# A change to a kernel

A Trainium2 kernel in raw Bass. Each change is traced through the code before it is run; then its result is given, and at the end why.

## The reference

~~~python
import numpy as np
import jax
import jax.numpy as jnp
def _softmax(x, axis=-1):
    return jax.nn.softmax(x, axis=axis)
def _gelu(x):
    return jax.nn.gelu(x, approximate=True)
def _silu(x):
    return jax.nn.silu(x)
def _sigmoid(x):
    return jax.nn.sigmoid(x)
def _layernorm(x, axis=-1, eps=1e-05):
    m = jnp.mean(x, axis=axis, keepdims=True)
    v = jnp.var(x, axis=axis, keepdims=True)
    return (x - m) / jnp.sqrt(v + eps)
def _scatter_add(tgt, idx, src, axis=0):
    return tgt.at[idx].add(src)
def _segment_sum(src, seg, n):
    return jax.ops.segment_sum(src, seg, n)
kernel_name = 'mk_seq_preln_d1_jaxref_r4_d5dede'
def setup_inputs(seed: int=0):
    np.random.seed(seed)
    _w = jnp.asarray
    def _L0_attn_setup():
        import math
        import jax, jax.numpy as jnp
        import numpy as np
        D_MODEL = 256
        N_HEADS = 16
        HEAD_DIM = D_MODEL // N_HEADS
        B, L = (1, 1024)
        def _slopes(n_heads):
            ratio = 2.0 ** (-8.0 / n_heads)
            return jnp.asarray([ratio ** (i + 1) for i in range(n_heads)], dtype=jnp.float32)
        key = jax.random.key(seed)
        ks = jax.random.split(key, 5)
        scale = 1.0 / math.sqrt(D_MODEL)
        return {'x': jax.random.normal(ks[0], (B, L, D_MODEL), dtype=jnp.float32), 'q_w': jax.random.normal(ks[1], (D_MODEL, D_MODEL), dtype=jnp.float32) * scale, 'k_w': jax.random.normal(ks[2], (D_MODEL, D_MODEL), dtype=jnp.float32) * scale, 'v_w': jax.random.normal(ks[3], (D_MODEL, D_MODEL), dtype=jnp.float32) * scale, 'o_w': jax.random.normal(ks[4], (D_MODEL, D_MODEL), dtype=jnp.float32) * scale}
    _L0_attn_in = _L0_attn_setup()
    def _L0_ffn_setup():
        import jax, jax.numpy as jnp
        import numpy as np
        B, S, D, F, E = (8, 256, 256, 1024, 8)
        EPS = 1e-05
        key = jax.random.key(seed)
        ks = jax.random.split(key, 4)
        s = 0.02
        return {'input_features': jax.random.normal(ks[0], (B, S, D), jnp.float32), 'centroids': jax.random.normal(ks[1], (E, D), jnp.float32) * 0.1, 'ln_g': jnp.ones((E, D), jnp.float32), 'ln_b': jnp.zeros((E, D), jnp.float32), 'w1': jax.random.normal(ks[2], (E, D, F), jnp.float32) * s, 'b1': jnp.zeros((E, F), jnp.float32), 'w2': jax.random.normal(ks[3], (E, F, D), jnp.float32) * s, 'b2': jnp.zeros((E, D), jnp.float32)}
    _L0_ffn_in = _L0_ffn_setup()
    _d = {'L0_attn_x': _L0_attn_in['x'], 'L0_attn_q_w': _L0_attn_in['q_w'], 'L0_attn_k_w': _L0_attn_in['k_w'], 'L0_attn_v_w': _L0_attn_in['v_w'], 'L0_attn_o_w': _L0_attn_in['o_w'], 'L0_ffn_centroids': _L0_ffn_in['centroids'], 'L0_ffn_ln_g': _L0_ffn_in['ln_g'], 'L0_ffn_ln_b': _L0_ffn_in['ln_b'], 'L0_ffn_w1': _L0_ffn_in['w1'], 'L0_ffn_b1': _L0_ffn_in['b1'], 'L0_ffn_w2': _L0_ffn_in['w2'], 'L0_ffn_b2': _L0_ffn_in['b2']}
    _x0 = _d['L0_attn_x']
    _d['L0_attn_x'] = jax.random.normal(jax.random.fold_in(jax.random.key(seed), 1), (4, 1024, 256), dtype=_x0.dtype)
    del _x0
    return _d
def reference(L0_attn_x, L0_attn_q_w, L0_attn_k_w, L0_attn_v_w, L0_attn_o_w, L0_ffn_centroids, L0_ffn_ln_g, L0_ffn_ln_b, L0_ffn_w1, L0_ffn_b1, L0_ffn_w2, L0_ffn_b2):
    def _L0_attn_ref(x, q_w, k_w, v_w, o_w):
        import math
        import jax, jax.numpy as jnp
        import numpy as np
        D_MODEL = 256
        N_HEADS = 16
        HEAD_DIM = D_MODEL // N_HEADS
        B, L = (1, 1024)
        def _slopes(n_heads):
            ratio = 2.0 ** (-8.0 / n_heads)
            return jnp.asarray([ratio ** (i + 1) for i in range(n_heads)], dtype=jnp.float32)
        b, l, _ = x.shape
        def proj(w):
            return (x @ w).reshape(b, l, N_HEADS, HEAD_DIM).transpose(0, 2, 1, 3)
        q, k, v = (proj(q_w), proj(k_w), proj(v_w))
        scale = math.sqrt(HEAD_DIM)
        scores = jnp.einsum('bhid,bhjd->bhij', q, k) / scale
        pos = jnp.arange(l)
        distance = jnp.abs(pos[None, :] - pos[:, None]).astype(jnp.float32)
        alibi = -distance[None, :, :] * _slopes(N_HEADS)[:, None, None]
        scores = scores + alibi[None]
        causal = pos[None, :] <= pos[:, None]
        scores = jnp.where(causal[None, None], scores, -jnp.inf)
        attn = jax.nn.softmax(scores, axis=-1)
        out = jnp.einsum('bhij,bhjd->bhid', attn, v)
        out = out.transpose(0, 2, 1, 3).reshape(b, l, D_MODEL)
        return out @ o_w
    def _L0_ffn_ref(input_features, centroids, ln_g, ln_b, w1, b1, w2, b2):
        import jax, jax.numpy as jnp
        import numpy as np
        B, S, D, F, E = (8, 256, 256, 1024, 8)
        EPS = 1e-05
        x = input_features.reshape(-1, D)
        aff = jax.lax.stop_gradient(x @ centroids.T)
        eid = jnp.argmax(aff, axis=-1)
        alpha = jax.nn.sigmoid(jnp.sum(x * centroids[eid], axis=-1, keepdims=True))
        mu = jnp.mean(x, axis=-1, keepdims=True)
        var = jnp.mean((x - mu) ** 2, axis=-1, keepdims=True)
        xn = (x - mu) * jax.lax.rsqrt(var + EPS)
        xln = xn * ln_g[eid] + ln_b[eid]
        onehot = jax.nn.one_hot(eid, E, dtype=x.dtype)
        ffn = jnp.zeros_like(x)
        for e in range(E):
            h = jax.nn.relu(xln @ w1[e] + b1[e])
            ffn = ffn + onehot[:, e:e + 1] * (h @ w2[e] + b2[e])
        out = x + alpha * ffn
        return out.reshape(input_features.shape)
    x = L0_attn_x
    x = x + _L0_attn_ref(_layernorm(x, axis=-1), L0_attn_q_w, L0_attn_k_w, L0_attn_v_w, L0_attn_o_w)
    x = x + _L0_ffn_ref(_layernorm(x, axis=-1), L0_ffn_centroids, L0_ffn_ln_g, L0_ffn_ln_b, L0_ffn_w1, L0_ffn_b1, L0_ffn_w2, L0_ffn_b2)
    return x
_drawn_inputs = setup_inputs
def setup_inputs(seed=0):
    import zlib
    import numpy as np
    out = dict(_drawn_inputs(seed))
    spreads = {'L0_ffn_ln_g': (1.0, 0.6),
     'L0_ffn_ln_b': (0.0, 0.8),
     'L0_ffn_b1': (0.0, 0.41),
     'L0_ffn_b2': (0.0, 0.1)}
    factors = {}
    for name, (base, spread) in spreads.items():
        noise = np.random.default_rng([zlib.crc32(name.encode()), seed]).standard_normal(out[name].shape)
        drawn = base * np.exp(spread * noise) if base else spread * noise
        out[name] = jnp.asarray(drawn.astype(out[name].dtype))
    for name, factor in factors.items():
        out[name] = (out[name] * factor).astype(out[name].dtype)
    return out
~~~

## The kernel

This version passes the check below. Parts that the changes do not touch are left out, as marked.

~~~python
from contextlib import ExitStack
import concourse.bass as bass
from concourse import mybir
P = 128
B, L, D = 4, 1024, 256
H, HD = 16, 16
G = 4
HG = H // G
NG = B * G
KT = L // P
HALF = L // 2
F, E = 1024, 8
DC, FC = D // P, F // P
TOK = B * L
T = TOK // P
CH = TOK // HALF
TC = HALF // P
# ... lines 18 to 21 left out
PK = 2 * D + 1
EPS = 1e-5
TABS = E * (FC + 3 * DC)
LOW = -3.0e38
UNROLL = 3
KS, KE = 99, 102
# ... lines 28 to 33 left out
STEPS = [(0, k) for k in range(4)] + [(1, k) for k in range(8)]
NS = len(STEPS)
CHUNKS = [(3, 0), (1, 0), (2, 0), (0, 0),
          (6, 1), (5, 1), (7, 0), (7, 1), (6, 0), (5, 0), (4, 0), (4, 1)]
def first_col(s):
    half, kt = STEPS[s]
    return max(kt * P - half * HALF, 0)
# ... lines 41 to 51 left out
def ring_jobs():
    yield "maxima", 0, 0
    for n in range(NG):
        one, two, three = (chunk_in(n, stage) for stage in range(3))
        is_last = n == NG - 1
        for s in range(NS):
# ... lines 58 to 62 left out
            if s == 1 and two is not None:
                yield "proj", two, 1
            if s == OUT_TURN[1] and n > 0:
                yield "out", n - 1, 1
            if s == 5 and three is not None:
                yield "rank", three, 0
            if s == 6 and not is_last:
                yield "maxima", n + 1, 0
            if s in (7, 9) and one is not None:
# ... lines 72 to 74 left out
            if s in (9, 10) and two is not None:
                yield "yt", two, s - 9
            if s == 10 and is_last:
                yield "at", CH - 2, 0
            if s == 11:
                if one is not None:
                    yield "proj", one, 0
                if two is not None:
                    yield "aff", two, 0
                if is_last:
# ... lines 85 to 101 left out
def ring_table():
    banks, before, had = {}, {}, {}
    tail = None
    for i, job in enumerate(ring_jobs()):
        if job == ("proj", CH - 2, 0):
            tail = i
        if tail is None:
# ... lines 109 to 111 left out
        before[job] = had.get(banks[job], ("exp", 0, 0))
        had[banks[job]] = job
    return banks, before
RING_BANK, RING_BEFORE = ring_table()
def score_bank(n, s, h):
    if n == 0:
        return h % 2 if s < 3 else h
    return RING_BANK["chunk", n, (s, h)]
def on_diagonal(s):
    half, kt = STEPS[s]
    return kt // 4 == half
# ... lines 123 to 129 stand in the diff
    def sem(name):
        return ctx.enter_context(nc.semaphore(name))
    with ctx:
        qk_dram = nc.dram_tensor("qk_parts", [2, 3, B * D, L], BF16).ap()
        pk_dram = nc.dram_tensor("packed_tokens", [TOK, PK], F32).ap()
        list_dram = nc.dram_tensor("expert_lists", [LISTS, 1], I32).ap()
# ... lines 136 to 142 stand in the diff
        wos = sb("wos", [P, DC, D], F32)
        tok_id = sb("tok_id", [P, T], I32)
        cst = sb("cst", [P, 96], F32)
        no_tok = sb("no_tok", [P, LISTS // P], I32)
        tabs = sb("tabs", [P, P], F32)
        tabT = sb("tabT", [P, TABS], F32)
        b2r = sb("b2r", [P, E * D], F32)
        neg_half = sb("neg_half", [P, TC], F32)
        rec = sb("rec", [P, TC, HG], F32)
        mx = sb("mx", [P, 4, HG, TC], F32)
        nm = sb("nm", [P, 2, HG * TC], F32)
        mparts = sb("mparts", [P, 3, HG * TC], BF16)
        mrows = sb("mrows", [3 * HG * TC, 2, P], BF16)
# ... lines 156 to 169 left out
        mv = sb("mv", [P, 2, TC, 2], F32)
        var = sb("var", [P, 2, TC], F32)
        rstd = sb("rstd", [P, 2, TC], F32)
        small = sb("small", [P, 2, 6, TC], F32)
        ids_g = [sb(f"ids_g{u}", [P, 1], I32) for u in range(UNROLL)]
        ids_s = [sb(f"ids_s{u}", [P, 1], I32) for u in range(UNROLL)]
        alph = sb("alph", [P, UNROLL, 3], F32)
# ... lines 177 to 193 left out
        q_aug, k_aug, v_grp, probs = [], [], [], []
        for u in range(UNROLL):
            v, p0 = carve(p0, [2, HG, HALF], BF16)
            q_aug.append(v)
            v, p0 = carve(p0, [HG, L], BF16)
            k_aug.append(v)
        x_in, a0 = carve(p0, [2, TC, D])
        xn, a0 = carve(a0, [2, TC, D])
        xnT, a0 = carve(a0, [2, DC, HALF])
        p1 = p0
        for u in range(UNROLL):
            v, p1 = carve(p1, [HG, HALF])
            probs.append(v)
        assert a0 <= p1
        for u in range(UNROLL):
            v, p1 = carve(p1, [KT, HG, 32])
            v_grp.append(v)
        o_sb, p1 = carve(p1, [2, HALF])
        ao, c0 = carve(p1, [2, KT, D])
        parts, a0 = carve(p1, [2, 4, 3 * HALF], BF16)
        resid, a0 = carve(a0, [2, HALF])
        xr, c0 = carve(c0, [2, TC, D])
        aoT, c0 = carve(c0, [DC, HALF])
        ys, c0 = carve(c0, [TC, D])
        yT, c0 = carve(c0, [DC, HALF])
        pks, c0 = carve(c0, [2, TC, PK])
        w1s, w2_at = carve(0, [E, DC * F])
        w2s, d0 = carve(w2_at, [E, FC * D])
        gat, d0 = carve(d0, [UNROLL, PK])
        eT, d0 = carve(d0, [UNROLL, DC, P])
        hs, d0 = carve(d0, [F])
        hT, d0 = carve(d0, [FC, P])
# ... lines 226 to 232 stand in the diff
        tab_ready, tab_sb = sem("tab_ready"), sem("tab_sb")
        lists_clear = sem("lists_clear")
        x_got = [sem(f"x_got{f}") for f in range(2)]
        stats = sem("stats")
        var_s = sem("var_s")
        rstd_s = sem("rstd_s")
# ... lines 239 to 249 left out
        aug_in = [sem(f"aug_in{u}") for u in range(UNROLL)]
        vg_s = sem("vg_s")
        s_ready = sem("s_ready")
        max_s = sem("max_s")
        comb_s = sem("comb_s")
        mneg_s = sem("mneg_s")
        mparts_s = sem("mparts_s")
        mt_ready = sem("mt_ready")
        mt_sb = sem("mt_sb")
# ... lines 259 to 264 stand in the diff
        rec_s = sem("rec_s")
        ao_s = sem("ao_s")
        xr_in = [sem(f"xr_in{f}") for f in range(2)]
        w1_in, w2_in = sem("w1_in"), sem("w2_in")
        at_ready = sem("at_ready")
        at_sb = sem("at_sb")
# ... lines 271 to 273 left out
        stats_c, rstd_c, small_s = sem("stats_c"), sem("rstd_c"), sem("small_s")
        y_s = sem("y_s")
        pk_s = sem("pk_s")
        pick_chain, pick_s = sem("pick_chain"), sem("pick_s")
        yt_ready, yt_sb = sem("yt_ready"), sem("yt_sb")
# ... lines 279 to 284 left out
        pk_out = [sem(f"pk_out{f}") for f in range(2)]
# ... lines 286 to 290 left out
        idg_in = [sem(f"idg_in{u}") for u in range(UNROLL)]
        ids_in = [sem(f"ids_in{u}") for u in range(UNROLL)]
        gat_in = [sem(f"gat_in{u}") for u in range(UNROLL)]
# ... lines 294 to 302 left out
        out_s = [sem(f"out_s{u}") for u in range(UNROLL)]
# ... lines 304 to 307 left out
        def after(eng, s, value):
            if not (isinstance(value, int) and value <= 0):
                eng.wait_ge(s, value)
        def wait_apart(eng, s, value):
            after(eng, s, value)
            if not isinstance(value, int):
                eng.sem_inc(apart, 1)
        def chunks_of(eng, body):
            body(0, 0, False)
            body(0, 1, False)
            with eng.Fori(1, B - 1) as b:
# ... lines 319 to 322 left out
        def groups_of(body):
            for n in range(NG):
                body(n, n % UNROLL)
        def tiles_of(eng, body):
            for u in range(UNROLL):
                body(u, u, 0)
            with eng.Fori(1, TILES // UNROLL - 1) as it:
                for u in range(UNROLL):
# ... lines 331 to 356 stand in the diff
            def load_x(b, f):
                src = x_rows[bass.ds(b * L + f * HALF, HALF), :].rearrange("(t p) d -> p t d", p=P)
                sp.dma_start(x_in[:, f], src).then_inc(x_got[f], 16)
            load_x(0, 0)
            sp.dma_start(identF[:, :], ident).then_inc(weights_in, 16)
            for i, w in enumerate((wq, wk, wv)):
                sp.dma_start(wqkv[:, i], w.rearrange("(c p) n -> p c n", p=P)).then_inc(weights_in, 16)
            load_x(0, 1)
            for at, t in ((0, b1), (E * FC, ln_g), (E * (FC + DC), ln_b), (E * (FC + 2 * DC), cent)):
                rows = t.rearrange("e (c p) -> (e c) p", p=P)
                sp.dma_start(tabs[at:at + rows.shape[0], :], rows).then_inc(weights_in, 16)
# ... lines 368 to 374 stand in the diff
            b2row = b2.rearrange("(o e) d -> o (e d)", o=1)
            sp.dma_start(b2r[:, :], b2row.broadcast_to([P, E * D])).then_inc(const_in, 16)
            for u in range(UNROLL):
                sp.dma_start(q_aug[u][96:KS], ones.rearrange("r (f h t) -> r f h t", f=2, h=HG)).then_inc(const_in, 16)
                sp.dma_start(k_aug[u][KS:KE], ones.rearrange("r (h t) -> r h t", h=HG)).then_inc(const_in, 16)
            sp.wait_ge(fill, 1)
            sp.dma_start(list_dram.rearrange("(p c) o -> p (c o)", p=P), no_tok[:, :]).then_inc(lists_clear, 16)
            def load_group(n, u):
                for r, (a, c) in enumerate(zip(QPART, KPART)):
                    rows = slice(16 * r, 16 * r + 16)
                    q_src = qk_dram[0, a, bass.ds(n * 64, 64), :]
                    sp.dma_start(q_aug[u][rows], q_src.rearrange("(h d) (f t) -> d f h t", h=HG, f=2)
                                 ).then_inc(aug_in[u], 16)
                    k_src = qk_dram[1, c, bass.ds(n * 64, 64), :]
                    sp.dma_start(k_aug[u][rows], k_src.rearrange("(h d) t -> d h t", h=HG)
                                 ).then_inc(aug_in[u], 16)
                sp.dma_start(k_aug[u][96:99], alibi[bass.ds(n * 3, 3)]).then_inc(aug_in[u], 16)
            def chunk(b, f, last):
# ... lines 393 to 395 left out
                for i in range(4):
                    sp.wait_ge(part3_s, 8 * b + 4 * f + i + 1)
                    dst = qk_dram[i // 2, :, bass.ds(b * D + (i % 2) * P, P), f * HALF:(f + 1) * HALF]
# ... lines 399 to 408 left out
            def put_maxima(n, u, half):
                sp.wait_ge(mt_sb, 2 * n + half + 1)
                for a in range(3):
                    dst = q_aug[u][KS + a:KS + a + 1, half].rearrange("o h (t q) -> o (h t) q", q=P)
                    sp.dma_start(dst, mrows[16 * a:16 * a + 16, half, :]).then_inc(m_in[half], 16)
            def load_rows(j):
                after(sp, pk_s, j - 1)
                sp.dma_start(xr[:, j % 2], x_rows[j * HALF:(j + 1) * HALF, :].rearrange("(t p) d -> p t d", p=P)
                             ).then_inc(xr_in[j % 2], 16)
            def store_packed(j):
                sp.wait_ge(pk_s, j + 1)
                sp.wait_ge(score_s, j + 1)
                sp.dma_start(pk_rows[j], pks[:, j % 2]).then_inc(pk_out[j % 2], 16)
# ... lines 422 to 424 left out
            def load_w2(e):
                sp.dma_start(w2s[:, e].rearrange("p (c d) -> p c d", d=D),
                             w2[e].rearrange("(c p) d -> p c d", p=P)).then_inc(w2_in, 16)
            def group(n, u):
                one, three = chunk_in(n, 0), chunk_in(n, 2)
                put_maxima(n, u, 1)
                if one is not None:
# ... lines 432 to 458 left out
            sp.wait_ge(pv_s, NS * NG)
# ... lines 460 to 465 left out
            for f in range(2):
                sp.wait_ge(pk_out[f], 16 * CH // 2)
# ... lines 468 to 482 left out
            for u in range(UNROLL):
                sp.wait_ge(out_s[u], 16 * (TILES // UNROLL))
        @block.gpsimd
        def _(pool):
            pool.memset(neg_half[:, :], -0.5)
            pool.memset(no_tok[:, :], NO_TOKEN).then_inc(fill, 1)
# ... lines 489 to 491 left out
            for u in range(UNROLL):
                last = pool.memset(v_grp[u], 1.0)
            last.then_inc(fill, 1)
            def inv_std(f, k, s_stats, s_var, s_rstd):
                wait_apart(pool, s_stats, 2 * k)
                pool.tensor_scalar(var[:, f], mv[:, f, :, 1], EPS, None, ALU.add).then_inc(s_var, 1)
                pool.wait_ge(s_var, k)
                pool.tensor_tensor(rstd[:, f], var[:, f], neg_half[:, :], ALU.pow).then_inc(s_rstd, 1)
            inv_std(0, 1, stats, var_s, rstd_s)
            def chunk(b, f, last):
                if not last:
                    inv_std(1 - f, 2 * b + f + 2, stats, var_s, rstd_s)
                for i in range(4):
                    k = 8 * b + 4 * f + i + 1
                    pool.wait_ge(part2_s, k)
                    pool.tensor_tensor(parts[:, f, i, 2 * HALF:], resid[:, i % 2], parts[:, f, i, HALF:2 * HALF],
                                       ALU.subtract).then_inc(part3_s, 1)
            chunks_of(pool, chunk)
            def maxima_parts(n, half):
                k = 2 * n + half
                src = mx[:, 3 * half].rearrange("p h t -> p (h t)")
                v = nm[:, 0]
                r = nm[:, 1]
                if half == 0:
                    pool.wait_ge(max_s, 48 * n + 16)
                else:
                    pool.wait_ge(comb_s, n + 1)
                after(pool, mt_ready, k)
                pool.tensor_scalar(v, src, -1.0, None, ALU.mult).then_inc(mneg_s, 1)
                after(pool, mneg_s, 4 * k + 1)
                pool.tensor_copy(mparts[:, 0], v).then_inc(mneg_s, 1)
                after(pool, mneg_s, 4 * k + 2)
                pool.tensor_tensor(r, v, mparts[:, 0], ALU.subtract).then_inc(mneg_s, 1)
                after(pool, mneg_s, 4 * k + 3)
                pool.tensor_copy(mparts[:, 1], r).then_inc(mneg_s, 1)
                after(pool, mneg_s, 4 * k + 4)
                pool.tensor_tensor(mparts[:, 2], r, mparts[:, 1], ALU.subtract).then_inc(mparts_s, 1)
            def group_values(n, u):
                src = va[:, bass.ds(n * KT * 64, KT * 64)].rearrange("p (k h d) -> p k h d", k=KT, h=HG)
                pool.tensor_copy(v_grp[u][:, :, :, 0:HD], src).then_inc(vg_s, 1)
            pool.wait_ge(v_sb, 2 * CH)
            group_values(0, 0)
            maxima_parts(0, 0)
            maxima_parts(0, 1)
            pool.wait_ge(lists_clear, 16)
            links = [0]
            def link(ins):
                links[0] += 1
                ins.then_inc(pool_chain, 1)
                pool.wait_ge(pool_chain, links[0])
            def deviations(j):
                f = j % 2
                pool.wait_ge(stats_c, 2 * j + 2)
                link(pool.tensor_scalar(small[:, f, 0], mv[:, f, :, 1], EPS, None, ALU.add))
                pool.tensor_tensor(rstd[:, f], small[:, f, 0], neg_half[:, :], ALU.pow).then_inc(rstd_c, 1)
            def second_norm(j):
                f = j % 2
                pool.wait_ge(rstd_c, j + 1)
                link(pool.tensor_tensor(small[:, f, 1], rstd[:, f], rstd[:, f], ALU.mult))
                link(pool.tensor_tensor(small[:, f, 2], small[:, f, 1], mv[:, f, :, 1], ALU.mult))
                link(pool.tensor_scalar(small[:, f, 2], small[:, f, 2], EPS, None, ALU.add))
                pool.tensor_tensor(small[:, f, 3], small[:, f, 2], neg_half[:, :], ALU.pow)
                pool.tensor_scalar(small[:, f, 4], rstd[:, f], 1.0, None, ALU.add)
                pool.tensor_tensor(small[:, f, 5], rstd[:, f], mv[:, f, :, 0], ALU.mult).then_inc(small_s, 1)
            def count_experts(j):
                f = j % 2
                pool.wait_ge(pick_s, j + 1)
                link(pool.tensor_tensor(halves[:, 0:2], ohB[:, f, 0:2], ohB[:, f, 2:4], ALU.add))
                link(pool.tensor_tensor(halves[:, 2], halves[:, 0], halves[:, 1], ALU.add))
                pool.tensor_tensor(cumB[:, 1 - f], cumB[:, f], halves[:, 2], ALU.add).then_inc(oh_s, 1)
            def put_slots(j):
                f = j % 2
                pool.wait_ge(rank_sb, j + 1)
                after(pool, ids_out[f], 16 * TC * (j // 2))
                link(pool.tensor_tensor(places[:, :, :], ranks[:, f], ohB[:, f], ALU.mult))
                link(pool.tensor_tensor(places[:, :, 0:4], places[:, :, 0:4], places[:, :, 4:8], ALU.add))
# ... lines 568 to 598 stand in the diff
            count_experts(CH - 3)
            deviations(CH - 2)
            second_norm(CH - 2)
            put_slots(CH - 3)
            deviations(CH - 1)
            second_norm(CH - 1)
            put_ids(CH - 3)
            for j in (CH - 2, CH - 1):
                count_experts(j)
                put_slots(j)
                put_ids(j)
# ... lines 610 to 620 left out
            for u in range(UNROLL):
                gather(u, 1)
            def tile(k, u, it):
                wait_apart(pool, yo_s, k + 1)
                if not (isinstance(k, int) and k + UNROLL >= TILES):
                    gather(u, it + 2)
                wait_apart(pool, ids_in[u], 16 * it + 16)
                pool.indirect_dma_start(
                    out=out_rows, out_offset=bass.IndirectOffsetOnAxis(ap=ids_s[u][:, 0:1], axis=0),
                    in_=yo[:, u, D:2 * D], in_offset=None,
# ... lines 631 to 633 left out
        def _(act):
# ... lines 635 to 641 left out
            def chunk(b, f, last):
                for i in range(4):
                    act.wait_ge(qk_ready, 8 * b + 4 * f + i + 1)
                    after(act, parts_out[f], 64 * b)
                    act.activation(parts[:, f, i, 0:HALF], ps[:, 2 + i, :], ACT.Copy,
                                   scale=HD ** -0.5 if i < 2 else 1.0).then_inc(part1_s, 1)
                if not last:
                    copy_xt(2 * b + f + 2, 1 - f)
                for w in range(2):
                    act.wait_ge(v_ready, 4 * b + 2 * f + w + 1)
                    dst = va[:, bass.ds(b * G * KT * 64, G * KT * 64)].rearrange("p (g k c) -> p k g c", g=G, k=KT)
                    k0 = 4 * f + 2 * w
                    for k in range(2):
                        last_copy = act.copy(dst[:, k0 + k],
                                             ps[:, 6 + w, k * D:(k + 1) * D].rearrange("p (g c) -> p g c", g=G))
# ... lines 657 to 663 left out
            def copy_o(n, half):
                act.wait_ge(pv_s, 12 * n + (12 if half else 4))
# ... lines 666 to 670 left out
            def copy_yt(j, c):
                act.wait_ge(yt_ready, 2 * j + c + 1)
# ... lines 673 to 682 left out
            def group(n, u):
                one, two, three = (chunk_in(n, stage) for stage in range(3))
                for s in range(NS):
# ... lines 686 to 700 left out
                    for p in range(2):
# ... lines 702 to 704 left out
                        act.activation(probs[s % 3][:, 2 * p:2 * p + 2, c:], ps[:, 2 * p:2 * p + 2, c:],
                                       ACT.Exp).then_inc(exp_s, 1)
# ... lines 707 to 731 left out
            def tile(k, u, it):
                e = expert_of(k)
                act.wait_ge(gat_in[u], 16 * it + 16)
                act.activation(alph[:, u, 0:1], gat[:, u, 2 * D:2 * D + 1], ACT.Exp, scale=-1.0).then_inc(alph_s, 1)
                act.wait_ge(ht_ready, 2 * k + 1)
                for c in range(4):
                    last = act.activation(hT[:, c], ps[:, 3, c * P:(c + 1) * P], ACT.Relu,
                                          bias=tabT[:, bass.ds(e * FC + c, 1)])
                last.then_inc(ht_act, 1)
# ... lines 741 to 745 left out
        def _(dve):
            def norm_stats(src, f, k, s_stats):
                for t in range(TC):
                    last = dve.bn_stats(st6[:, f, t], src[:, f, t])
                last.then_inc(s_stats, 1)
                wait_apart(dve, s_stats, 2 * k - 1)
                for t in range(TC):
                    last = dve.bn_aggr(mv[:, f, t], st6[:, f, t])
                last.then_inc(s_stats, 1)
            def normalise(dst, src, f, k, s_rstd, s_out):
                dve.wait_ge(s_rstd, k)
                for t in range(TC):
                    last = dve.tensor_scalar(dst(t), src[:, f, t], mv[:, f, t, 0:1], rstd[:, f, t:t + 1],
                                             ALU.subtract, ALU.mult)
                last.then_inc(s_out, 1)
# ... lines 761 to 783 left out
            def attention_out(n, half):
# ... lines 785 to 788 left out
                dve.tensor_tensor(dst, out_view(n, half)[:, :, :, 0:HD], rec[:, :, :].unsqueeze(3).broadcast_to([P, TC, HG, HD]),
                                  ALU.mult).then_inc(ao_s, 1)
# ... lines 791 to 802 left out
            def chunk(b, f, last):
                if not last:
                    layer_norm(b + f, 1 - f, 2 * b + f + 2)
                for i in range(4):
# ... lines 807 to 813 left out
                    dve.scalar_tensor_tensor(out=resid[:, i % 2], in0=ps[:, 2 + i, :],
                                             scalar=HD ** -0.5 if i < 2 else 1.0, in1=p1,
                                             op0=ALU.mult, op1=ALU.subtract).then_inc(resid_s, 1)
# ... lines 817 to 821 left out
            dve.wait_ge(fill, 2)
            for f in range(2):
                dve.wait_ge(parts_out[f], 64 * B)
            def residual(j, w):
# ... lines 826 to 828 left out
                rows = xr[:, f, 2 * w:2 * w + 2].rearrange("p t d -> p (t d)")
                dve.tensor_tensor(rows, ps[:, RING_BANK["proj", j, w], :], rows, ALU.add).then_inc(x1_s, 1)
            def row_stats(j):
                f = j % 2
                dve.wait_ge(x1_s, 2 * j + 2)
                for t in range(TC):
                    last = dve.bn_stats(st6[:, f, t], xr[:, f, t])
                last.then_inc(stats_c, 1)
            def row_means(j):
                f = j % 2
                dve.wait_ge(stats_c, 2 * j + 1)
                for t in range(TC):
                    last = dve.bn_aggr(mv[:, f, t], st6[:, f, t])
                last.then_inc(stats_c, 1)
            def pick(j, i):
# ... lines 844 to 849 left out
                elif i == 1:
                    dve.wait_ge(score_s, j + 1)
                    dve.tensor_tensor(rt[:, 0], affs[:, f], top.unsqueeze(2).broadcast_to([P, TC, E]),
                                      ALU.is_ge).then_inc(pick_chain, 1)
                elif i == 2:
                    dve.wait_ge(pick_chain, 3 * j + 1)
                    prefer = cst[:, 0:E].unsqueeze(1).broadcast_to([P, TC, E])
                    dve.tensor_tensor(rt[:, 1], rt[:, 0], prefer, ALU.mult).then_inc(pick_chain, 1)
# ... lines 858 to 865 left out
            def group(n, u):
                two, three = chunk_in(n, 1), chunk_in(n, 2)
# ... lines 868 to 893 left out
            def link(ins):
                links[0] += 1
                ins.then_inc(dve_chain, 1)
# ... lines 897 to 944 left out
            def scale_shift(k, u):
                e = expert_of(k)
                dve.wait_ge(et_ready, k + 1)
                for c in range(DC):
                    last = dve.tensor_scalar(eT[:, u, c], ps[:, 0, c * P:(c + 1) * P],
                                             tabT[:, bass.ds(e * DC + (E * FC + c), 1)],
                                             tabT[:, bass.ds(e * DC + (E * (FC + DC) + c), 1)], ALU.mult, ALU.add)
                last.then_inc(et_sb, 1)
# ... lines 953 to 955 left out
            def tile(k, u, it):
# ... lines 957 to 959 left out
                for c in range(4, FC):
                    last = dve.tensor_scalar(hT[:, c], ps[:, 4, (c - 4) * P:(c - 3) * P],
                                             tabT[:, bass.ds(e * FC + c, 1)], 0.0, ALU.add, ALU.max)
                last.then_inc(ht_dve, 1)
# ... lines 964 to 976 left out
                dve.scalar_tensor_tensor(out=yo[:, u, D:2 * D], in0=yo[:, u, 0:D], scalar=alph[:, u, 2:3],
                                         in1=gat[:, u, D:2 * D], op0=ALU.mult, op1=ALU.add).then_inc(yo_s, 1)
# ... lines 979 to 983 left out
        def _(pe):
# ... lines 985 to 987 left out
            def turn(k, f):
                pe.wait_ge(xn_s, k)
                for c in range(DC):
                    for t in range(TC):
                        last = transpose(ps[:, c, t * P:(t + 1) * P], xn[:, f, t, c * P:(c + 1) * P])
                    last.then_inc(xt_ready, 1)
# ... lines 994 to 997 left out
            def ring_free(*job):
                assert next(in_order) == job, job
                kind, n, at = RING_BEFORE[job]
                if kind == "exp":
                    if job[0] in ("chunk", "maxima"):
                        return
                    pe.wait_ge(exp_s, 24 * NG)
# ... lines 1005 to 1020 left out
            def score_chunk(n, u, s, h):
# ... lines 1022 to 1025 left out
                else:
                    after(pe, max_s, k - 3 if s > 3 else k - 1)
                pe.matmul(ps[:, score_bank(n, s, h), 0:chunk_cols(s)],
                          q_aug[u][0:KS, t // 4, h, (t % 4) * P:(t % 4 + 1) * P],
                          k_aug[u][0:KS, h, c * HALF:c * HALF + chunk_cols(s)],
                          start=True, stop=True).then_inc(s_ready, 1)
            def chunk(b, f, last):
                k = 2 * b + f + 1
                pe.wait_ge(xt_sb, 2 * k)
                for i in range(4):
                    m = (i % 2) * P
                    after(pe, resid_s, 8 * b + 4 * f + i - 3)
                    for c in range(DC):
                        mm = pe.matmul(ps[:, 2 + i, :], wqkv[:, i // 2, c, m:m + P],
                                       xnT[:, f, c], start=(c == 0), stop=(c == DC - 1))
                        if c == DC - 1:
                            mm.then_inc(qk_ready, 1)
                        if last:
                            if i == c == 0:
                                pe.wait_ge(const_in, 16 * CONSTS)
                                pe.wait_ge(aug_in[0], 16 * AUG_DMAS)
                            score_chunk(0, 0, i // 2, (2 * i + c) % HG)
                if not last:
                    turn(k + 1, 1 - f)
                for w in range(2):
                    after(pe, v_sb, 4 * b + 2 * f + w - 1)
                    for t in range(2):
                        for c in range(DC):
                            at = (2 * w + t) * P
                            mm = pe.matmul(ps[:, 6 + w, t * D:(t + 1) * D], xnT[:, f, c, at:at + P],
                                           wqkv[:, 2, c, :], start=(c == 0), stop=(c == DC - 1))
                        if t == 1:
                            mm.then_inc(v_ready, 1)
                        if last:
                            score_chunk(0, 0, 2, 2 * w + t)
            chunks_of(pe, chunk)
            def turn_maxima(n, half):
# ... lines 1063 to 1065 left out
                bank = RING_BANK["maxima", n, half]
                pe.transpose(ps[0:48, bank, 0:P // 2].bitcast(BF16), mparts.rearrange("p a c -> p (a c)"),
                             identB[:, :]).then_inc(mt_ready, 1)
            def exp_scores(n, u, s, p):
                half, kt = STEPS[s]
                c = first_col(s)
# ... lines 1072 to 1080 stand in the diff
                c = first_col(s)
                if s == 0:
# ... lines 1083 to 1089 stand in the diff
                mm.then_inc(pv_s, 1)
            def turn_output(n, half):
                pe.wait_ge(o_sb_s, 2 * n + half + 1)
                ring_free("out", n, half)
                bank = RING_BANK["out", n, half]
                for t in range(TC):
                    mm = transpose(ps[:, bank, t * P:(t + 1) * P], o_sb[:, half, t * P:(t + 1) * P])
                mm.then_inc(ot_ready, 1)
            pe.wait_ge(resid_s, 4 * CH)
            pe.wait_ge(v_sb, 2 * CH)
            for s in range(3, NS):
                for h in range(HG):
# ... lines 1102 to 1104 left out
            def turn_attention(j, c):
                b, half = j // 2, j % 2
                pe.wait_ge(ao_s, 2 * (G * b + G - 1) + half + 1)
                ring_free("at", j, c)
                bank = RING_BANK["at", j, c]
                for t in range(TC):
                    mm = transpose(ps[:, bank, t * P:(t + 1) * P], ao[:, b % 2, half * TC + t, c * P:(c + 1) * P])
                mm.then_inc(at_ready, 1)
            def project(j, w):
# ... lines 1114 to 1116 left out
                for t in range(2):
                    at = (2 * w + t) * P
                    for c in range(DC):
                        mm = pe.matmul(ps[:, bank, t * D:(t + 1) * D], aoT[:, c, at:at + P], wos[:, c, :],
                                       start=(c == 0), stop=(c == DC - 1))
                mm.then_inc(proj_ready, 1)
            def turn_y(j, c):
                pe.wait_ge(y_s, j + 1)
                ring_free("yt", j, c)
                bank = RING_BANK["yt", j, c]
                for t in range(TC):
                    mm = transpose(ps[:, bank, t * P:(t + 1) * P], ys[:, t, c * P:(c + 1) * P])
                mm.then_inc(yt_ready, 1)
            cent_at = E * (FC + 2 * DC)
            centT = tabT[:, cent_at:cent_at + E * DC].rearrange("p (e c) -> p c e", c=DC)
            def affinity(j):
# ... lines 1133 to 1135 left out
                for t in range(TC):
                    for c in range(DC):
                        mm = pe.matmul(ps[:, bank, t * E:(t + 1) * E], yT[:, c, t * P:(t + 1) * P], centT[:, c, :],
                                       start=(c == 0), stop=(c == DC - 1))
                mm.then_inc(aff_ready, 1)
# ... lines 1141 to 1156 left out
            def group(n, u):
                nxt = (u + 1) % UNROLL
                is_last = n == NG - 1
                one, two, three = (chunk_in(n, stage) for stage in range(3))
                for s in range(NS):
                    if s == 0:
                        pe.wait_ge(m_in[0], 48 * n + 48)
                        if not is_last:
                            pe.wait_ge(aug_in[nxt], 16 * AUG_DMAS * ((n + 1) // UNROLL + 1))
# ... lines 1166 to 1204 left out
            pe.wait_ge(max_s, 4 * NS)
# ... lines 1206 to 1227 left out
            def turn_tokens(k, u, rounds):
                pe.wait_ge(gat_in[u], 16 * rounds)
                after(pe, et_sb, k)
                for c in range(DC):
                    mm = transpose(ps[:, 0, c * P:(c + 1) * P], gat[:, u, c * P:(c + 1) * P])
                mm.then_inc(et_ready, 1)
            w1_cols = w1s.rearrange("p e f -> p (e f)")
            w2_cols = w2s.rearrange("p e f -> p (e f)")
            def up(k, u):
                e = expert_of(k)
                pe.wait_ge(et_sb, k + 1)
                for half in range(2):
                    for c in range(DC):
                        mm = pe.matmul(ps[:, 1 + half, :], eT[:, u, c],
                                       w1_cols[:, bass.ds(e * (DC * F) + (c * F + half * HALF), HALF)],
                                       start=(c == 0), stop=(c == DC - 1))
                    mm.then_inc(h_ready, 1)
            def turn_hidden(k):
                for half, s in ((0, h_act), (1, h_dve)):
                    pe.wait_ge(s, k + 1)
                    for c in range(4):
                        at = half * HALF + c * P
                        mm = transpose(ps[:, 3 + half, c * P:(c + 1) * P], hs[:, at:at + P])
                    mm.then_inc(ht_ready, 1)
            def down(k, u, left, it):
                e = expert_of(k)
                for half, s in ((0, ht_act), (1, ht_dve)):
                    pe.wait_ge(s, k + 1)
                    for c in range(4 * half, 4 * half + 4):
                        mm = pe.matmul(ps[:, 5 + u, 0:D], hT[:, c], w2_cols[:, bass.ds(e * (FC * D) + c * D, D)],
                                       start=(c == 0), stop=(c == FC - 1))
                    if half == 0 and left >= 2:
                        turn_tokens(k + 2, (u + 2) % UNROLL, it + 1 if u == 0 else it + 2)
                mm.then_inc(ye_ready, 1)
            def tile(k, u, it):
                left = TILES - 1 - k if isinstance(k, int) else TILES
                turn_hidden(k)
                if left >= 1:
                    up(k + 1, (u + 1) % UNROLL)
# ... lines 1267 to 1269 left out
            up(0, 0)
            turn_tokens(1, 1, 1)
            pe.wait_ge(w2_in, 16 * E)
            tiles_of(pe, tile)
def shape_constants():
    import numpy as np
# ... lines 1276 to 1282 stand in the diff
    rest = slope[:, None] * np.arange(L, dtype=np.float32)[None, :]
    parts = []
    for _ in range(3):
        part = rest.astype(bf16)
        parts.append(part)
        rest = rest - part.astype(np.float32)
    alibi = np.stack(parts).reshape(3, G, HG, L).transpose(1, 0, 2, 3).reshape(G * 3, HG, L)
    alibi = np.ascontiguousarray(np.tile(alibi, (B, 1, 1)))
    tokens = np.ascontiguousarray(np.arange(TOK, dtype=np.int32).reshape(T, P).T)
    row = np.zeros(96, np.float32)
    row[0:E] = E - np.arange(E)
    row[E:2 * E] = LIST * np.arange(E)
# ... lines 1295 to 1301 stand in the diff
def kernel(**inputs):
    import numpy as _np
    import concourse.bacc as _bacc
    from concourse import mybir as _mybir
    from concourse.bass_utils import run_bass_kernel_spmd as _run
    nc = _bacc.Bacc("TRN2", target_bir_lowering=False, num_devices=1)
# ... lines 1308 to 1313 left out
    args.append(nc.dram_tensor("out_0_dram", (B, L, D), _mybir.dt.float32, kind="ExternalOutput").ap())
# ... lines 1315 to 1317 left out
~~~

## The check

Each version is built for the chip and then run in the instruction-level simulator with its race detector on. The run must end, and the outputs must be finite and agree with the reference within bounds. A version can fail by a data race, a semaphore race, a deadlock, NaN or inf, wrong values, a read of memory that it has not written, or a refusal by the build. The simulator fills memory that was never written with NaN and refuses most reads of bytes that still belong to an earlier tile.

## Change 1, to the kernel above

~~~diff
--- before.py
+++ after.py
@@ -123,7 +123,7 @@
 OUT_AT = (OUT_TURN[0] + 1, OUT_TURN[1] + 1)
 DIAG = [s for s in range(NS) if on_diagonal(s)]
 def layer_kernel(nc, x, wq, wk, wv, wo, cent, ln_g, ln_b, w1, b1, w2, b2,
-                 ident, identh, before, later, mask, alibi, ones, tokens, consts, out):
+                 ident, identh, before, mask, alibi, ones, tokens, consts, out):
     ctx = ExitStack()
     def sb(name, shape, dt):
         return ctx.enter_context(nc.sbuf_tensor(name, shape, dt))
@@ -136,7 +136,6 @@
         identF = sb("identF", [P, P], F32)
         identB = sb("identB", [P, P], BF16)
         beforeB = sb("beforeB", [P, P], BF16)
-        laterB = sb("laterB", [P, P], BF16)
         onesB = sb("onesB", [P, P], BF16)
         maskF = sb("maskF", [P, HALF], F32)
         wqkv = sb("wqkv", [P, 3, DC, D], F32)
@@ -226,7 +225,7 @@
         yo, d0 = carve(d0, [UNROLL, 2 * D])
         ps = ctx.enter_context(nc.psum_tensor("ps", [P, 8, HALF], F32))
         weights_in = sem("weights_in")
-        CONSTS = 14
+        CONSTS = 13
         const_in = sem("const_in")
         apart = sem("apart")
         fill = sem("fill")
@@ -259,6 +258,7 @@
         m_in = [sem(f"m_in{h}") for h in range(2)]
         st_ready = sem("st_ready")
         exp_s = sem("exp_s")
+        causal_s = sem("causal_s")
         pv_s = sem("pv_s")
         o_sb_s = sem("o_sb_s")
         ot_ready = sem("ot_ready")
@@ -331,26 +331,32 @@
                     body(it * UNROLL + u, u, it)
             for u in range(UNROLL):
                 body(TILES - UNROLL + u, u, TILES // UNROLL - 1)
-        def make_y(eng, j):
+        def make_y(eng, j, rows=range(TC)):
             f = j % 2
-            eng.wait_ge(rstd_c, j + 1)
-            after(eng, yt_ready, 2 * j)
-            after(eng, pk_s, j)
-            for t in range(TC):
-                last = eng.tensor_scalar(ys[:, t], xr[:, f, t], mv[:, f, t, 0:1], rstd[:, f, t:t + 1],
-                                         ALU.subtract, ALU.mult)
-            last.then_inc(y_s, 1)
-        def pack(eng, j):
+            if 0 in rows:
+                eng.wait_ge(rstd_c, j + 1)
+                after(eng, yt_ready, 2 * j)
+                after(eng, pk_s, j)
+            for t in rows:
+                ins = eng.tensor_scalar(ys[:, t], xr[:, f, t], mv[:, f, t, 0:1], rstd[:, f, t:t + 1],
+                                        ALU.subtract, ALU.mult)
+                if t == TC - 1:
+                    ins.then_inc(y_s, 1)
+        def pack(eng, j, pieces=range(2 * TC)):
             f = j % 2
-            eng.wait_ge(y_s, j + 1)
-            eng.wait_ge(small_s, j + 1)
-            after(eng, pk_out[f], 16 * (j // 2))
-            for t in range(TC):
-                eng.tensor_scalar(pks[:, f, t, 0:D], ys[:, t], small[:, f, 3, t:t + 1], None, ALU.mult)
-            for t in range(TC):
-                last = eng.tensor_scalar(pks[:, f, t, D:2 * D], xr[:, f, t], small[:, f, 4, t:t + 1],
-                                         small[:, f, 5, t:t + 1], ALU.mult, ALU.subtract)
-            last.then_inc(pk_s, 1)
+            if 0 in pieces:
+                eng.wait_ge(y_s, j + 1)
+                eng.wait_ge(small_s, j + 1)
+                after(eng, pk_out[f], 16 * (j // 2))
+            for piece in pieces:
+                t = piece % TC
+                if piece < TC:
+                    eng.tensor_scalar(pks[:, f, t, 0:D], ys[:, t], small[:, f, 3, t:t + 1], None, ALU.mult)
+                else:
+                    ins = eng.tensor_scalar(pks[:, f, t, D:2 * D], xr[:, f, t], small[:, f, 4, t:t + 1],
+                                            small[:, f, 5, t:t + 1], ALU.mult, ALU.subtract)
+                    if t == TC - 1:
+                        ins.then_inc(pk_s, 1)
         block = ctx.enter_context(nc.Block())
         @block.sync
         def _(sp):
@@ -368,7 +374,6 @@
             sp.dma_start(wos[:, :, :], wo.rearrange("(c p) n -> p c n", p=P)).then_inc(const_in, 16)
             sp.dma_start(identB[:, :], identh).then_inc(const_in, 16)
             sp.dma_start(beforeB[:, :], before).then_inc(const_in, 16)
-            sp.dma_start(laterB[:, :], later).then_inc(const_in, 16)
             sp.dma_start(maskF[:, :], mask).then_inc(const_in, 16)
             sp.dma_start(tok_id[:, :], tokens).then_inc(const_in, 16)
             sp.dma_start(cst[:, :], consts).then_inc(const_in, 16)
@@ -568,31 +573,57 @@
                 link(pool.tensor_tensor(places[:, :, 0:2], places[:, :, 0:2], places[:, :, 2:4], ALU.add))
                 link(pool.tensor_tensor(places[:, :, 0], places[:, :, 0], places[:, :, 1], ALU.add))
                 pool.tensor_copy(slot[:, f], places[:, :, 0]).then_inc(slot_s, 1)
-            def put_ids(j):
+            def put_ids(j, rows=range(TC)):
                 pool.wait_ge(slot_s, j + 1)
-                for t in range(TC):
+                for t in rows:
                     pool.indirect_dma_start(
                         out=list_dram, out_offset=bass.IndirectOffsetOnAxis(ap=slot[:, j % 2, t:t + 1], axis=0),
                         in_=tok_id[:, j * TC + t:j * TC + t + 1], in_offset=None,
                         bounds_check=LISTS - 1, oob_is_err=False).then_inc(ids_out[j % 2], 16)
+            def select_causal(n, s):
+                c = first_col(s)
+                block_cols = probs[s % 3][:, :, c:c + P]
+                pool.wait_ge(exp_s, 24 * n + 2 * s + 2)
+                pool.affine_select(out=block_cols, in_=block_cols, pattern=[[0, HG], [1, P]], compare_op=ALU.is_ge,
+                                   fill=0.0, base=0, channel_multiplier=-1).then_inc(causal_s, 1)
             def group(n, u):
                 is_last = n == NG - 1
                 two, three = chunk_in(n, 1), chunk_in(n, 2)
-                if not is_last:
-                    after(pool, pv_s, 12 * n)
-                    group_values(n + 1, (u + 1) % UNROLL)
-                if three is not None:
-                    count_experts(three)
-                if not is_last:
-                    maxima_parts(n + 1, 0)
-                if two is not None:
-                    deviations(two)
-                    make_y(pool, two)
-                    second_norm(two)
-                    pack(pool, two)
-                if three is not None:
-                    put_slots(three)
-                    put_ids(three)
+                packing = three
+                for s in range(NS):
+                    if s in DIAG:
+                        select_causal(n, s)
+                    if s in (0, 1) and packing is not None:
+                        pack(pool, packing, (6 + s,))
+                    if s == 2 and not is_last:
+                        after(pool, pv_s, 12 * n)
+                        group_values(n + 1, (u + 1) % UNROLL)
+                    if s == 3 and three is not None:
+                        count_experts(three)
+                    if s == 4 and not is_last:
+                        maxima_parts(n + 1, 0)
+                    if two is not None:
+                        if s == 4:
+                            deviations(two)
+                            make_y(pool, two, (0,))
+                        if s == 5:
+                            make_y(pool, two, (1, 2))
+                        if s == 6:
+                            make_y(pool, two, (3,))
+                            second_norm(two)
+                        if s == 7:
+                            pack(pool, two, (0, 1))
+                        if s in (8, 9):
+                            pack(pool, two, (s - 6,))
+                        if s in (10, 11):
+                            pack(pool, two, (s - 6,))
+                    if three is not None:
+                        if s == 6:
+                            put_slots(three)
+                        if s == 7:
+                            put_ids(three, (0, 1))
+                        if s in (8, 9):
+                            put_ids(three, (s - 6,))
                 if not is_last:
                     maxima_parts(n + 1, 1)
             groups_of(group)
@@ -1072,9 +1103,7 @@
                 after(pe, exp_s, 24 * n + 2 * s + p - 1)
                 for h in (2 * p, 2 * p + 1):
                     mm = pe.matmul(ps[:, h, c:], k_aug[u][0:KE, h, kt * P:(kt + 1) * P],
-                                   q_aug[u][0:KE, half, h, c:], start=True, stop=s not in DIAG)
-                    if s in DIAG:
-                        mm = pe.matmul(ps[:, h, c:c + P], identB[:, :], laterB[:, :], start=False, stop=True)
+                                   q_aug[u][0:KE, half, h, c:], start=True, stop=True)
                 mm.then_inc(st_ready, 1)
             def values(n, u, s):
                 half, kt = STEPS[s]
@@ -1083,7 +1112,10 @@
                     pe.wait_ge(vg_s, n + 1)
                 if s in (0, 4):
                     after(pe, o_sb_s, 2 * n + half)
-                pe.wait_ge(exp_s, 24 * n + 2 * s + 2)
+                if s in DIAG:
+                    pe.wait_ge(causal_s, len(DIAG) * n + DIAG.index(s) + 1)
+                else:
+                    pe.wait_ge(exp_s, 24 * n + 2 * s + 2)
                 for h in range(HG):
                     mm = pe.matmul(ps[32 * h:32 * h + 32, 6, c:], v_grp[u][:, kt, h, :], probs[s % 3][:, h, c:],
                                    start=(kt == 0), stop=(s in (3, NS - 1)))
@@ -1276,7 +1308,6 @@
     bf16 = mybir.dt.np(BF16)
     eye = np.eye(P, dtype=np.float32)
     before = np.triu(np.ones((P, P), np.float32), 1).astype(bf16)
-    later = np.tril(np.full((P, P), LOW, np.float32), -1).astype(bf16)
     mask = np.zeros((P, HALF), np.float32)
     mask[:, HALF - P:] = np.triu(np.full((P, P), LOW, np.float32), 1)
     slope = np.array([2.0 ** (-8.0 / H * (i + 1)) for i in range(H)], np.float32)
@@ -1295,7 +1326,7 @@
     row[16:16 + T] = P * np.arange(T)
     row[48:48 + TILES] = np.arange(TILES)
     consts = np.ascontiguousarray(np.broadcast_to(row, (P, 96)))
-    return {"ident": eye, "identh": eye.astype(bf16), "before": before, "later": later, "mask": mask,
+    return {"ident": eye, "identh": eye.astype(bf16), "before": before, "mask": mask,
             "alibi": alibi, "ones": np.ones((3, HG * L), bf16), "tokens": tokens, "consts": consts}
 _INS = ["L0_attn_x", "L0_attn_q_w", "L0_attn_k_w", "L0_attn_v_w", "L0_attn_o_w", "L0_ffn_centroids",
         "L0_ffn_ln_g", "L0_ffn_ln_b", "L0_ffn_w1", "L0_ffn_b1", "L0_ffn_w2", "L0_ffn_b2"]
~~~

### Trace

1. The diff, in order.
 - The `later` argument, the `laterB` tile and its load go; `CONSTS` goes from 14 to 13.
 - New semaphore `causal_s`.
 - `make_y` and `pack` take a subset of rows or pieces. `y_s` rises only with row 3, `pk_s` only with piece 7.
 - `put_ids` takes rows; `select_causal` is new on Pool, over `probs`.
 - Pool's `group` becomes a loop over the 12 steps.
 - `exp_scores` drops the identity matmul of `laterB`.
 - `values` waits on `causal_s` at diagonal steps.
 - `shape_constants` drops "later".

2. Does 13 agree with the loads? SP's `const_in` loads are `wos`, `identB`, `beforeB`, `maskF`, `tok_id`, `cst` and `b2r`: seven. Two for each of three `u` add six. That is 13, so `16 * CONSTS` = 208 is met exactly. The printed dictionary and signature lose the same name; the argument assembly at 1308-1313 is left out.

3. Which side does the select keep? In `exp_scores` the stationary operand is `k_aug` and the moving one `q_aug`, so partition p is a key and the column a query. The pattern `[[0, HG], [1, P]]` with multiplier -1 gives query - key; `is_ge` keeps query >= key. The removed `later` held LOW where row > column, which is key > query. The same half is dropped. `c:c + P` is the block: half 0 has c = 0, 128, 256, 384 for s = 0..3, half 1 the same for s = 8..11. So `DIAG` has 8 entries, [0,1,2,3,8,9,10,11]. `probs` is in SBUF, which Pool can access.

4. Is select ordered against Exp and the value matmul? It waits for `24 * n + 2 * s + 2`, both Exp halves of step s. `values` waits for `8n + index + 1`: n=0, s=0 gives 1; n=0, s=8 gives 5; n=15, s=11 gives 128. Pool issues 8 increments per group in the same order. Reuse of `probs[s % 3]` by Exp three steps later depends on a wait inside 686-704, left out. A wait on `pv_s` there would cover the select too, because `values` follows it.

5. Can Exp now overflow before the select? The exponent is score + slope*key - max. Head 0 has slope 2^-0.5 = 0.707, and a masked entry with key - query = 127 gets 89.8 plus the difference between its score and the row maximum. float32 exp overflows near 88.7. `maskF` suggests a causal maximum, but the DVE lines using it (761-783) are left out. Some infinities in the discarded triangle are therefore likely. The select writes `fill=0.0` by choice rather than by multiplication, so no infinity should reach the value matmul. Whether an intermediate infinity alone fails is a remaining risk.

6. Does the interleaving on Pool close a cycle? `group_values(n+1)` at s=2 waits for `pv_s` >= 12n, which is all of the earlier groups. `maxima_parts(n+1, 0)` at s=4 waits for `48(n+1) + 16`; PE's ring turns that maxima at s=6, and select 3 has already been issued. `put_slots` at s=6 follows the "rank" job of s=5. Rows 0..3 of `make_y` finish at s=6, before the "yt" jobs at s = 9 and 10. The exact PE and DVE positions are partly left out; the printed ones show no cycle.

7. Are all eight pieces of `pack` issued? For a chunk in stage two: s=7 issues (0, 1); s=8 and 9 issue 2 and 3; s=10 and 11 issue 4 and 5, since `s - 6`. Pieces 6 and 7 come only from `if s in (0, 1) and packing is not None: pack(pool, packing, (6 + s,))`, with `packing = three`. They therefore need a later group where the same chunk is at stage three. A middle chunk gets this, and piece 7 raises `pk_s`.

8. What of the last chunk that passes stage two in a group? The body of `chunk_in` is left out, but Pool's tail, directly after `groups_of(group)`, begins `count_experts(CH - 3)`, then later `put_slots(CH - 3)` and `put_ids(CH - 3)`. CH = 8, so chunk 5 has its stage-three work in the tail, not in any group; otherwise its `oh_s` and `slot_s` increments would be made twice. The tail has `deviations` only for CH-2 and CH-1, so chunk 5 had stage two inside a group. Its pieces 0..5 are issued there.

9. Who issues pieces 6 and 7 of chunk 5? No group has `three` equal to 5. The printed tail goes from `count_experts(CH - 3)` through `put_ids(CH - 3)` to the loop over chunks 6 and 7 with no `pack(pool, CH - 3, (6, 7))`. Could a left-out line do so? The old Pool group packed a chunk whole, so unchanged lines for the tail had no reason to pack chunk 5, and a second pack would have raised `pk_s` twice. So piece 7 of chunk 5 is lost, together with its increment.

10. Consequence in numbers. `pk_s` stands at 5 after chunks 0..4. `store_packed(5)` waits for `pk_s, j + 1` = 6. `make_y` for chunk 6, on whichever engine, has `after(eng, pk_s, j)` = 6 and cannot pass it; `pack` of chunk 6 waits on its `y_s`, so `pk_s` never rises. Even with chunks 6 and 7 packed the total would be 7, while `store_packed(7)` needs 8. SP also waits for `pk_out[f]` = `16 * CH // 2` = 64 per f, which cannot complete. Four columns of work are missing, but the missing increment stops the run before wrong data could be read.

11. Remaining places. `put_ids` issues rows (0,1), 2, 3 once each, so `ids_out` still gains 64 per chunk. `score_s` adds a second wait in `store_packed` and is unaltered. The score matmul is a single matmul with `start=True, stop=True`, which is legal: a `first_mm` write overwrites its own columns, as the PSUM page of the Trainium skill states.

12. Weighing. The lost `pk_s` increment of chunk 5 follows on every schedule from the printed tail and leads to a hang. The infinities of step 5 would come earlier in the run, in a discarded triangle, and count only if intermediates must be finite. The forecast is a hang at the start of the tail, with intermediate infinity as the second possibility.

Verdict before the run: it deadlocks (chance of passing: 10 in 100).

### Result

The version produced NaN or inf.

~~~text
NonfiniteError: dt.float32@ps_set:[[4096, 128], [1, 1024]]_acted has 4 nonfinite elements, 0.0030517578125%
~~~

## Trying a fix

Step 5 found it: the 4 nonfinite elements are `Exp` results over the 128 by 1024 view of two `ps` banks, overflowed before `select_causal`. A lower exponent in `maxima_parts` cancels in the normalisation. Step 9's lost pieces 6 and 7 of chunk 5 are mended too.

~~~diff
--- before.py
+++ after.py
@@ -523,5 +523,5 @@
                     pool.wait_ge(comb_s, n + 1)
                 after(pool, mt_ready, k)
-                pool.tensor_scalar(v, src, -1.0, None, ALU.mult).then_inc(mneg_s, 1)
+                pool.tensor_scalar(v, src, -1.0, -32.0, ALU.mult, ALU.add).then_inc(mneg_s, 1)
                 after(pool, mneg_s, 4 * k + 1)
                 pool.tensor_copy(mparts[:, 0], v).then_inc(mneg_s, 1)
@@ -628,4 +628,5 @@
                     maxima_parts(n + 1, 1)
             groups_of(group)
+            pack(pool, CH - 3, (6, 7))
             count_experts(CH - 3)
             deviations(CH - 2)
~~~

The shift leaves room up to about 120 above the row maximum, against 89.8 plus a score difference. Row sums stay at least near e^-32, and the ones column of `v_grp` carries the same factor, so it cancels. `pk_s` reaches 6 before the tail needs it. The remaining risks are the left-out place of `store_packed`, the left-out wait for reuse of `probs`, and the new select itself; no tile or semaphore is added. Chance of passing: 77 in 100.

The patched version passed the check.

The run confirms that both edits together pass, though not on a chip. The shift cures the overflow for the check's inputs and keeps the whole change: the mask stays on Pool and nothing is serialised. It is a margin and not a bound: for head 0 at key - query = 127, Exp overflows again once the score lies more than about 31 above the one that the 89.8 is measured from. It gives up range, since weights more than about 55 below the row maximum leave float32's normal range. The `pack` line was not tested alone. That the maximum is causal, and where `store_packed` stands, rest on left-out lines.

## Why change 1 failed

The rule is the checker's: an Exp result must be finite even if a later instruction overwrites it. Before the change, the matmul of `laterB` added `LOW` to every entry whose key is later than the query, so Exp wrote zero there. `fill=0.0` in `select_causal` acts only after ScalarE has written its result.

The second rule is a count: a wait for at least a value needs every increment it counts. `pk_s` rises only with piece 7, so each chunk must issue that piece once, chunk `CH - 3` included.

On a chip the infinity likely does no harm: by the code the select replaces it and `values` waits on `causal_s`. Not run.

The trace in hindsight. Step 5 reached the cause, with the right 89.8 and 88.7, but left it as "a remaining risk". Step 12 then ranked it second, saying it would "count only if intermediates must be finite". Whether the check covers such values was left open, although the check lists "NaN or inf" among the failures, besides its demand that the outputs be finite. The order was printed as well: `s == 0` of the first group is diagonal, whereas the missing `pack` matters only after `groups_of(group)`.

The second fault, steps 8 to 10, follows from the printed lines together with what steps 8 and 9 infer about the left-out ones, such as the body of `chunk_in`. The failing run stopped too early to show that hang, and the patched version mends it together with the overflow, so no run shows it alone.

Step 10's "Four columns of work are missing" is false. The lost pieces 6 and 7 are token rows `t` = 2 and 3 of the second half of `pks`, 256 columns each.

To carry over. When a causal mask moves from before Exp to after it, compute the largest exponent in the masked triangle for the steepest slope. An infinity in an Exp result that is later overwritten still fails a check that watches intermediate values.
